# Attention block followed by routed low-rank mixture-of-experts feed-forward, with scatter

A Trainium2 kernel in Tile, and a series of changes to it. Each change is traced through the code, then its result is given.

The kernel runs attention and a feed-forward on eight 512-token blocks, routes each token to two of eight experts, and scatters the token rows into the DRAM buffer `rows` by kind of expert pair. Eight 512-row windows named in `ORDER` are then loaded by `prepare`, run through a shared SwiGLU with low-rank expert terms by `experts`, and normalised and scattered into `out` by `end`. Each piece is a Python generator wrapped in `Stream`; a planner with a modelled clock picks which one issues next, and inside `tc.manual_schedule` the four compute engines keep the order so written. Gates such as `routed`, `moe` and `ended` keep a stream from issuing before the tiles and slots it needs are accounted for. If a window lacks tokens, `short` is raised and a final loop recomputes every block from `kept`.

## The inputs

The reference program's inputs, by name, type and shape:

~~~text
L0_attn_x: float32 [4, 1024, 256]
L0_attn_ln1_g: float32 [256]
L0_attn_ln1_b: float32 [256]
L0_attn_wq: float32 [256, 256]
L0_attn_wk: float32 [256, 256]
L0_attn_wv: float32 [256, 256]
L0_attn_wo: float32 [256, 256]
L0_attn_bo: float32 [256]
L0_attn_ln2_g: float32 [256]
L0_attn_ln2_b: float32 [256]
L0_attn_w_ff1: float32 [256, 1024]
L0_attn_b_ff1: float32 [1024]
L0_attn_w_ff2: float32 [1024, 256]
L0_attn_b_ff2: float32 [256]
L0_attn_w_d: float32 [256, 256]
L0_attn_b_d: float32 [256]
L0_ffn_norm_w: float32 [256]
L0_ffn_w1: float32 [1024, 256]
L0_ffn_w3: float32 [1024, 256]
L0_ffn_w2: float32 [256, 1024]
L0_ffn_gate_w: float32 [8, 256]
L0_ffn_a1: float32 [8, 16, 256]
L0_ffn_b1: float32 [8, 1024, 16]
L0_ffn_a3: float32 [8, 16, 256]
L0_ffn_b3: float32 [8, 1024, 16]
L0_ffn_a2: float32 [8, 16, 1024]
L0_ffn_b2: float32 [8, 256, 16]
~~~

## The kernel

This version passes the check below. Parts that the changes do not touch are left out, as marked.

~~~python
from contextlib import ExitStack
import concourse.bass as bass
import concourse.tile as tile
from concourse import mybir
from concourse.masks import make_identity, make_upper_triangular
from concourse._compat import with_exitstack
F32 = mybir.dt.float32
U32 = mybir.dt.uint32
I32 = mybir.dt.int32
AF = mybir.ActivationFunctionType
ALU = mybir.AluOpType
AX = mybir.AxisListType
P = 128
D = 256
DC = D // P
HEADS, DH = 4, 64
FF = 1024
FC = FF // P
E, R = 8, 16
SCALING = 2.0
QK_SCALE = DH ** -0.25
NB, NTOK = 4, 1024
TB = 4
BLK = TB * P
BPB = NTOK // BLK
NBLK = NB * BPB
HALF = P // 2
QUOTA = (4 * BLK, BLK, BLK)
REST = sum(QUOTA)
ROWS = REST + NBLK * BLK - min(QUOTA) + P
RW = 262
R_LO, R_HI, R_W, R_ID, R_SC, R_SH = range(D, D + 6)
ORDER = (
    ("LU", 0, 1, (512, 0, 0)), ("LU", 512, 3, (1024, 256, 256)), ("H", 2048, 3, (0, 0, 0)),
    ("LU", 1024, 5, (1536, 0, 0)), ("LU", 1536, 7, QUOTA), ("G", 3072, 7, (0, 0, 0)),
    ("H", 2560, 7, (0, 0, 0)), ("G", 3584, 7, (0, 0, 0)),
)
V_LN1G, V_LN1B, V_LN2G, V_LN2B, V_BFF2, V_NORM, V_BFF1 = 0, 2, 4, 6, 8, 10, 12
@with_exitstack
def sandwich_kernel(
# ... lines 41 to 62 left out
):
    nc = tc.nc
    PSUM = bass.MemoryType.PSUM
    wp = ctx.enter_context(tc.tile_pool(name="wp", bufs=1))
    sm = ctx.enter_context(tc.tile_pool(name="sm", bufs=2))
    xp = ctx.enter_context(tc.tile_pool(name="xp", bufs=3))
    sp = ctx.enter_context(tc.tile_pool(name="sp", bufs=2))
    bp = ctx.enter_context(tc.tile_pool(name="bp", bufs=1))
    big = ctx.enter_context(tc.tile_pool(name="big", bufs=2))
    qp = ctx.enter_context(tc.tile_pool(name="qp", bufs=2))
    mp1 = ctx.enter_context(tc.tile_pool(name="mp1", bufs=1))
    mp2 = ctx.enter_context(tc.tile_pool(name="mp2", bufs=2))
    ps = ctx.enter_context(tc.tile_pool(name="ps", bufs=2, space=PSUM))
    phh = ctx.enter_context(tc.tile_pool(name="phh", bufs=2, space=PSUM))
    pyy = ctx.enter_context(tc.tile_pool(name="pyy", bufs=1, space=PSUM))
    dr = ctx.enter_context(tc.tile_pool(name="dr", bufs=1, space=bass.MemoryType.DRAM))
    rows = dr.tile([ROWS, RW], F32, tag="rows", name="rows")
    kept = dr.tile([NBLK * BLK, RW], F32, tag="kept", name="kept")
    ident = wp.tile([P, P], F32, tag="ident", name="ident")
    make_identity(nc, ident)
    ones = wp.tile([P, P], F32, tag="ones", name="ones")
    nc.gpsimd.memset(ones, 1.0)
    neghalf = wp.tile([P, 2 * TB], F32, tag="neghalf", name="neghalf")
    nc.gpsimd.memset(neghalf, -0.5)
    eidx = wp.tile([P, E, R], F32, tag="eidx", name="eidx")
# ... lines 88 to 92 left out
    before = wp.tile([P, P], F32, tag="before", name="before")
    make_upper_triangular(nc, before, 1.0, diag=False)
    quota = wp.tile([P, 3, TB], F32, tag="quota", name="quota")
    second = wp.tile([P, 3, TB], F32, tag="second", name="second")
    origin = wp.tile([P, 3, TB], F32, tag="origin", name="origin")
# ... lines 98 to 101 left out
    full = wp.tile([P, 2 * BPB, 3], F32, tag="full", name="full")
# ... lines 103 to 106 left out
    count = wp.tile([P, 3], F32, tag="count", name="count")
    short = wp.tile([P, 3], F32, tag="short", name="short")
    nc.gpsimd.memset(count, 0.0)
    nc.gpsimd.memset(short, 0.0)
    number = wp.tile([P, TB], F32, tag="number", name="number")
    nc.gpsimd.iota(number, pattern=[[1, TB]], base=0, channel_multiplier=TB,
                   allow_small_or_imprecise_dtypes=True)
    flank = wp.tile([P, 2], F32, tag="flank", name="flank")
# ... lines 115 to 119 left out
    for c in range(DC):
        t = wp.tile([P, P], F32, tag=f"cbd{c}", name=f"cbd{c}")
# ... lines 122 to 124 left out
    def tokens(ap, i):
        return ap[i * BLK : (i + 1) * BLK, :].rearrange("(p t) d -> p t d", t=TB)
    def load_x(i):
        xt = xp.tile([P, TB, RW], F32, tag="x", name=f"x_{i}")
        nc.sync.dma_start(out=xt[:, :, 0:D], in_=tokens(x, i))
        xts[i] = xt
    def load_w(eng, src, shape, name, pattern=None, **kw):
        t = wp.tile(shape, F32, tag=name, name=name)
        eng.dma_start(out=t, in_=src.rearrange(pattern, **kw) if pattern else src)
        return t
# ... lines 135 to 141 left out
    wff2_s = mp1.tile([P, FC, D], F32, tag="actA", name="wff2_s")
# ... lines 143 to 155 left out
    free = {"V": 0.0, "A": 0.0, "G": 0.0}
    pe, idle = [0.0], [0.0]
    slots, last = [0.0, 0.0], [0]
    def now():
        return pe[0] / 2400.0 + idle[0]
    def plan(engine, cost, after):
        free[engine] = max(free[engine], now(), after) + cost
        return free[engine] + 0.1
    def V(cost, after=0.0):
        return plan("V", cost, after)
    def A(cost, after=0.0):
        return plan("A", cost, after)
    def G(cost, after=0.0):
        return plan("G", cost, after)
    def calm():
        return free["V"] - 0.5
    def psum(name):
        last[0] = slots.index(min(slots))
        slots[last[0]] = 1e9
        return ps.tile([P, BLK], F32, tag="ps", name=name)
    def read_out(end, slot=None):
        slots[last[0] if slot is None else slot] = end
        return end
    def blk(shape, tag, name):
        return bp.tile(shape, F32, tag=tag, name=name)
    def small(shape, tag, name, bufs=None):
        return sm.tile(shape, F32, tag=tag, name=name, **({"bufs": bufs} if bufs else {}))
    def mm(out_, lhsT, rhs, start, stop, **kw):
        pe[0] += 4 * max(rhs.shape[-1], 64) * min(lhsT.shape[0], lhsT.shape[-1], P) // P
        nc.tensor.matmul(out_, lhsT=lhsT, rhs=rhs, start=start, stop=stop, **kw)
    def flip(out_, in_):
        pe[0] += 2 * P
        nc.tensor.transpose(out_, in_, ident)
    def vcol(v, c):
        return vec[:, v + c : v + c + 1]
    def tiles(name):
        return (small([P, TB, 6], "st", f"st_{name}", 6),
                small([P, TB, 2], f"mv{name[:2]}", f"mv_{name}", 5))
    def stats(t, st, mv, js, after=0.0):
        for j in js:
            nc.vector.bn_stats(out=st[:, j, :], in_=t[:, j, 0:D])
            nc.vector.bn_aggr(out=mv[:, j, :], in_=st[:, j, :])
            end = V(0.57, after)
        return end
    def rsqrt(mv, eps, name, after=0.0):
        a = small([P, TB], "rsa", f"rsa_{name}", 6)
        r = small([P, TB], "rs", f"rs_{name}", 6)
        nc.vector.tensor_scalar(a, mv[:, :, 1], eps, None, ALU.add)
        nc.gpsimd.tensor_tensor(r, a, neghalf[:, 0:TB], ALU.pow)
        return a, r, G(1.0, V(0.15, after))
    def rsqrt2(mv, eps, eps2, name, tag, after=0.0):
        a = small([P, 2, TB], "r2a", f"r2a_{name}", 4)
        q = small([P, TB], "r2q", f"r2q_{name}", 4)
        r = small([P, 2, TB], tag, f"r2_{name}", 6)
        nc.vector.tensor_scalar(a[:, 0, :], mv[:, :, 1], eps, None, ALU.add)
        nc.vector.reciprocal(q, a[:, 0, :])
        nc.vector.tensor_tensor(q, q, mv[:, :, 1], ALU.mult)
        nc.vector.tensor_scalar(a[:, 1, :], q, eps2, None, ALU.add)
        nc.gpsimd.tensor_tensor(
            r.rearrange("p a t -> p (a t)"), a.rearrange("p a t -> p (a t)"), neghalf, ALU.pow
        )
        return r, G(1.0, V(0.6, after))
    def less_mean(mv, r, name):
        m = small([P, TB], "lm", f"lm_{name}", 6)
        nc.vector.scalar_tensor_tensor(m, mv[:, :, 0], -1.0, r, ALU.mult, ALU.mult)
        return m, V(0.15)
# ... lines 222 to 237 left out
    def transposed(src, name, evacuate):
        for c in range(DC):
            pt = psum(f"pt_{name}_{c}")
            for j in range(TB):
                flip(pt[:, j * P : (j + 1) * P], src[:, j, c * P : (c + 1) * P])
            evacuate(c, pt)
            end = read_out(A(0.6, now() + 0.2))
            yield end if c == DC - 1 else 0.0
    wff2d_s = wp.tile([P, FC, D], F32, tag="wff2d", name="wff2d")
    bff1_s = wp.tile([P, FC], F32, tag="bff1", name="bff1")
    cs_s = wp.tile([P, D], F32, tag="cs", name="cs")
# ... lines 249 to 269 left out
    def prepare_ff():
        wff2T = mp1.tile([P, DC, FF], F32, tag="actB", name="wff2T")
# ... lines 272 to 315 left out
    def front(b):
        z_t = big.tile([P, BPB * TB, D], F32, tag="big", name=f"z_{b}")
        k_t = big.tile([P, DC, NTOK], F32, tag="big", name=f"k_{b}")
# ... lines 319 to 339 left out
        def softmax(q_t, i):
# ... lines 341 to 348 left out
            qT = qp.tile([P, DC, BLK], F32, tag="qT", name=f"qT_{i}")
            qTs[i] = qT
            def to_q(c, pt):
                nc.scalar.copy(qT[:, c, :], pt)
# ... lines 353 to 357 left out
            def to_h(c, pt):
                nc.scalar.activation(
                    hT[:, c, :], pt, AF.Identity, bias=vcol(V_LN1B, c), scale=vcol(V_LN1G, c)
                )
# ... lines 362 to 427 left out
        zk = mix = mp1.tile([P, DC, D], F32, tag="mix", name=f"mix_{b}")
# ... lines 429 to 462 left out
    def middle(i):
        xt, qT, mix = xts[i], qTs[i], mixes[i // BPB]
        mv, r = norms[i]
        x1 = mp1.tile([P, TB, D], F32, tag="copy", name=f"x1_{i}") if i == 1 else blk([P, TB, D], "q", f"x1_{i}")
# ... lines 467 to 491 left out
        def to_h2(c, pt):
            nc.scalar.copy(h2T[:, c, :], pt)
# ... lines 494 to 498 left out
        gs = [big.tile([P, FC // 2, BLK], F32, tag="big", name=f"g_{i}_{h}") for h in range(2)]
# ... lines 500 to 553 left out
        yield from route(i, y)
    def normed(dst, row, end):
        ends = []
        for j in range(TB):
            sc, sh = row[:, j, R_SC : R_SC + 1], row[:, j, R_SH : R_SH + 1]
            if j % 2 == 0:
                nc.vector.tensor_scalar(dst[:, j, :], row[:, j, 0:D], sc, sh, ALU.mult, ALU.add)
                ends.append(V(0.41, end))
            else:
                nc.scalar.activation(dst[:, j, :], row[:, j, 0:D], AF.Identity, bias=sh, scale=sc)
                ends.append(A(0.4, end))
        return max(ends)
    routed = {}
    def route(i, t):
# ... lines 568 to 570 left out
        for c in range(DC):
# ... lines 572 to 574 left out
            gT = mp2.tile([P, BLK], F32, tag="gT", name=f"gT_{i}_{c}")
# ... lines 576 to 590 left out
        at = sm.tile([P, TB, 8], U32, tag="at", name=f"at_{i}")
        for j in range(TB):
            nc.vector.max(out=top[:, j, :], in_=lg[:, j, :])
            nc.vector.max_index(out=at[:, j, :], in_max=top[:, j, :], in_values=lg[:, j, :])
            V(0.3)
        yield calm()
        th = small([P, TB], "den", f"den_{i}")
        nc.vector.tensor_tensor(th, top[:, :, 1], top[:, :, 0], ALU.subtract)
        nc.scalar.activation(th, th, AF.Tanh, scale=0.5)
        d = A(0.2, V(0.15))
        atf = small([P, TB, 8], "atf", f"atf_{i}")
        nc.vector.tensor_copy(atf, at)
        e0, e1, lo, hi = atf[:, :, 0], atf[:, :, 1], xt[:, :, R_LO], xt[:, :, R_HI]
        nc.vector.tensor_tensor(lo, e0, e1, ALU.min)
        nc.vector.tensor_tensor(hi, e0, e1, ALU.max)
        kind = small([P, 3, TB], "kind", f"kind_{i}")
        nc.vector.tensor_scalar(kind[:, 2, :], lo, E / 2, None, ALU.is_ge)
        nc.vector.tensor_scalar(kind[:, 1, :], hi, E / 2, None, ALU.is_lt)
        nc.vector.tensor_tensor(kind[:, 0, :], kind[:, 1, :], kind[:, 2, :], ALU.add)
        nc.vector.tensor_scalar(kind[:, 0, :], kind[:, 0, :], -1.0, 1.0, ALU.mult, ALU.add)
        e = V(1.1)
        sg = small([P, TB], "sg", f"sg_{i}")
        nc.vector.tensor_tensor(sg, e1, e0, ALU.is_gt)
        nc.vector.tensor_scalar(sg, sg, 0.5, None, ALU.subtract)
        nc.vector.tensor_tensor(sg, sg, th, ALU.mult)
        nc.vector.tensor_scalar(xt[:, :, R_W], sg, 0.5, None, ALU.add)
        nc.vector.tensor_scalar(xt[:, :, R_ID], number, float(i * BLK), None, ALU.add)
        V(0.75, d)
        yield e
        pr = psum(f"pr_{i}")
        kf = kind.rearrange("p c t -> p (c t)")
        mm(pr[:, 0 : 3 * TB], before, kf, True, False, skip_group_check=True)
        mm(pr[:, 3 * TB : 6 * TB], ones, kf, False, True, skip_group_check=True)
        pc = small([P, 6 * TB], "pc", f"pc_{i}")
        nc.vector.tensor_copy(pc, pr[:, 0 : 6 * TB])
        read_out(V(0.15, now() + 0.2))
        yield calm()
        rank = small([P, 3, TB], "rank", f"rank_{i}")
        for j in range(TB):
            nc.vector.tensor_tensor(rank[:, :, j], pc[:, j : 3 * TB : TB], count, ALU.add)
            nc.vector.tensor_tensor(count, count, pc[:, 3 * TB + j : 6 * TB : TB], ALU.add)
        V(1.2)
        for k, (after, _) in enumerate(wants):
            if after == i:
                lack = small([P, 3], "lack", f"lack_{i}")
                nc.vector.tensor_tensor(lack, count, full[:, k, :], ALU.is_lt)
                nc.vector.tensor_tensor(short, short, lack, ALU.max)
                V(0.3)
        yield calm()
        row = small([P, 3, TB], "row", f"row_{i}")
        nc.vector.tensor_tensor(row, rank, second, ALU.is_ge)
        nc.vector.scalar_tensor_tensor(row, row, 256.0, rank, ALU.mult, ALU.add)
        nc.vector.tensor_tensor(row, row, origin, ALU.add)
        over = small([P, 3, TB], "over", f"over_{i}")
        past = small([P, 3, TB], "past", f"past_{i}")
        nc.vector.tensor_tensor(over, rank, quota, ALU.is_ge)
        nc.vector.tensor_tensor(past, rank, quota, ALU.subtract)
        nc.vector.tensor_scalar(past, past, 0.0, None, ALU.max)
        rest = small([P, TB], "rest", f"rest_{i}")
        nc.vector.tensor_reduce(rest, past.rearrange("p c t -> p t c"), AX.X, ALU.add)
        nc.vector.tensor_scalar(rest, rest, float(REST), None, ALU.add)
        nc.vector.tensor_tensor(past, rest.unsqueeze(1).to_broadcast([P, 3, TB]), row, ALU.subtract)
        nc.vector.tensor_tensor(past, past, over, ALU.mult)
        nc.vector.tensor_tensor(row, row, past, ALU.add)
        nc.vector.tensor_tensor(row, row, kind, ALU.mult)
        nc.vector.tensor_reduce(rest, row.rearrange("p c t -> p t c"), AX.X, ALU.add)
        to = sm.tile([P, TB], I32, tag="to", name=f"to_{i}")
        nc.vector.tensor_copy(to, rest)
        yield V(2.1)
        for j in range(TB):
            scatter(rows, to[:, j : j + 1], xt[:, j, :], ROWS - 1, "rows")
        nc.sync.dma_start(out=tokens(kept, i), in_=xt)
        routed[i] = G(4.5) + 3.0
    def scatter(dst, at, src, last_row, group):
        ins = nc.gpsimd.indirect_dma_start(
            out=dst[:, :], out_offset=bass.IndirectOffsetOnAxis(ap=at, axis=0), in_=src,
            in_offset=None, bounds_check=last_row, oob_is_err=False,
        ).ins
        if group in groups:
            tc.declare_no_dep(ins, group=group, reason="no two of these rows are the same")
        groups.add(group)
        tc.add_to_no_dep_group(group, ins)
    groups = set()
    moe, taken, ended = {}, set(), set()
    def prepare(n, kind, src):
        row = sp.tile([P, TB, RW], F32, tag="row", name=f"row_{n}")
        nc.sync.dma_start(out=row, in_=src)
        yield now() + 3.0
        u0 = mp2.tile([P, 2, BLK], F32, tag="u0", name=f"u0_{n}")
        t = u0.rearrange("p a n -> p (a n)").rearrange("p (t d) -> p t d", d=D)
        e = normed(t, row, 0.0)
        to = sm.tile([P, TB], I32, tag="back", name=f"back_{n}")
        nc.vector.tensor_scalar(to, row[:, :, R_ID], 0.0, NBLK * BLK - 1.0, ALU.max, ALU.min)
        V(0.15)
        yield e
        tT = mp2.tile([P, DC, BLK], F32, tag="tT", name=f"tT_{n}")
        def to_t(c, pt):
            nc.scalar.activation(tT[:, c, :], pt, AF.Copy, scale=vcol(V_NORM, c))
        yield from transposed(t, f"s{n}", to_t)
        yield calm()
        m0 = mp2.tile([P, BLK], F32, tag="m0", name=f"m0_{n}")
        m1 = mp2.tile([P, BLK], F32, tag="m1", name=f"m1_{n}")
        wt = mp2.tile([P, BLK], F32, tag="wt", name=f"wt_{n}")
        sel = mp1.tile([P, TB, P], F32, tag="sel0", name=f"sel_{n}")
        if kind == "LU":
            for j in range(TB):
                nc.vector.tensor_tensor(
                    sel[:, j, :].rearrange("p (h r) -> p h r", h=2), eidx_h,
                    row[:, j, R_LO : R_HI + 1].unsqueeze(2).to_broadcast([P, 2, HALF]),
                    ALU.is_equal,
                )
                e = V(0.24)
        elif kind == "H":
            for k in range(2):
                for j in range(2):
                    nc.vector.tensor_tensor(
                        sel[:, 2 * k + j, :].rearrange("p (h r) -> p h r", h=2), eidx_h,
                        row[:, j : TB : 2, R_LO + k : R_LO + k + 1].to_broadcast([P, 2, HALF]),
                        ALU.is_equal,
                    )
                    e = V(0.24)
        else:
            nc.vector.tensor_tensor(
                sel, eidx_b, row[:, :, R_LO : R_LO + 1].to_broadcast([P, TB, P]), ALU.is_equal
            )
            e = V(0.69)
# ... lines 717 to 723 left out
        if kind == "G":
            sel = mp1.tile([P, TB, P], F32, tag="sel0", name=f"sel1_{n}")
# ... lines 726 to 759 left out
        elif kind == "H":
            dm = mp1.tile([P, BLK], F32, tag="sel0", name=f"dm_{n}")
# ... lines 762 to 782 left out
        else:
            dm = mp1.tile([P, BLK], F32, tag="sel0", name=f"dm_{n}")
            nc.vector.tensor_tensor(dm, m1, m0, ALU.subtract)
            V(0.69)
            us.append(mp1.tile([P, 2, BLK], F32, tag="u1", name=f"u1_{n}"))
            for a in range(2):
                pu = psum(f"pu_{n}_{a}")
                for c in range(DC):
                    mm(pu, a13_s[:, c, a * P : (a + 1) * P], tT[:, c, :], c == 0, c == DC - 1)
                nc.vector.tensor_tensor(us[a][:, 0, :], pu, m0, ALU.mult)
                nc.vector.tensor_tensor(us[a][:, 1, :], pu, dm, ALU.mult)
                e = read_out(V(1.38, now() + 0.2))
                yield 0.0
        moe[n] = (row, to, tT, m0, m1, wt, us, e)
    W13 = ((w1_s, b1_s), (w3_s, b3_s))
    def experts(n, kind):
        row, to, tT, m0, m1, wt, us, ready = moe[n]
        halves = [mp1.tile([P, FC // 2, BLK], F32, tag=t, name=f"{t}_{n}") for t in ("actA", "actB")]
        low, high = slice(0, HALF), slice(HALF, P)
        HB = BLK // 2
        py = pyy.tile([P, 2, BLK], F32, tag="py", name=f"py_{n}")
        def new(tag, name):
            return mp2.tile([P, BLK], F32, tag=tag, name=f"{name}_{n}")
        def two(ap):
            return ap.rearrange("p (h n) -> p h n", h=2)
        def base(f):
            ph = phh.tile([P, 2, BLK], F32, tag="ph", name=f"ph_{n}_{f}")
            fs = slice(f * P, (f + 1) * P)
            for a, (w, _) in enumerate(W13):
                for c in range(DC):
                    if kind == "H":
                        for h in range(2):
                            mm(ph[:, h, a * HB : (a + 1) * HB], w[:, c, fs],
                               tT[:, c, h * HB : (h + 1) * HB], a == 0 and c == 0, False,
                               skip_group_check=True)
                    else:
                        mm(ph[:, a, :], w[:, c, fs], tT[:, c, :], c == 0,
                           kind == "LU" and c == DC - 1)
            return ph
        def swiglu(h1, h3, th, act, after):
            nc.scalar.activation(th, h1, AF.Tanh, scale=0.5)
            e = A(0.6, after)
            nc.vector.scalar_tensor_tensor(th, th, 1.0, h1, ALU.add, ALU.mult)
            nc.vector.tensor_tensor(act, th, h3, ALU.mult)
            return V(1.38, e)
        def inner(f, k, ph):
            fs = slice(f * P, (f + 1) * P)
            act = new(f"act{k}", f"act{k}_{f}")
            th = new("th", f"th{k}_{f}")
            if kind == "G":
                for a, (_, bw) in enumerate(W13):
                    mm(ph[:, a, :], bw[:, fs], us[a][:, k, :], False, True,
                       **({"skip_group_check": True} if k else {}))
                return act, swiglu(ph[:, 0, :], ph[:, 1, :], th, act, now() + 0.2)
            for a, (_, bw) in enumerate(W13):
                for h, r in enumerate((low, high)):
                    mm(ph[:, h, a * HB : (a + 1) * HB], bw[r, fs],
                       us[0][r, k, a * HB : (a + 1) * HB], False, a == 1, skip_group_check=True)
            return act, swiglu(ph[:, :, 0:HB], ph[:, :, HB:BLK], two(th), two(act), now() + 0.2)
        def down(f, acts):
            if kind == "G":
                for k in range(2):
                    mm(py[:, k, :], a2_s[:, f, :], acts[k], f == 0, f == FC - 1)
                return
            for k in range(2):
                for h, r in enumerate((low, high)):
                    mm(py[r, 0, k * HB : (k + 1) * HB], a2_s[:, f, r],
                       acts[k][:, h * HB : (h + 1) * HB], f == 0 and k == 0,
                       f == FC - 1 and k == 1, skip_group_check=True)
        def mixed(f, acts, e):
            ac = halves[f // 4][:, f % 4, :]
            nc.gpsimd.tensor_tensor(ac, acts[1], acts[0], ALU.subtract)
            nc.gpsimd.tensor_tensor(ac, ac, wt, ALU.mult)
            nc.gpsimd.tensor_tensor(ac, ac, acts[0], ALU.add)
            G(3.8, e)
        def halved(f, ph, bc):
            fs = slice(f * P, (f + 1) * P)
            for a, (_, bw) in enumerate(W13):
                mm(ph[:, a, :], bw[low, fs], us[0][low, a, :], False, True, skip_group_check=True)
                mm(py[:, a, :], bw[high, fs], us[0][high, a, :], True, True)
            at = now() + 0.2
            acts = [new(f"act{k}", f"act{k}_{f}") for k in range(2)]
            e = swiglu(ph[:, 0, :], ph[:, 1, :], new("th", f"th0_{f}"), acts[0], at)
            nc.vector.tensor_tensor(py, py, bc, ALU.add)
            e = V(1.22)
            return acts, swiglu(py[:, 0, :], py[:, 1, :], new("th", f"th1_{f}"), acts[1], e)
        def copied(f, ph):
            bc = mp1.tile([P, 2, BLK], F32, tag="copy", name=f"copy_{n}_{f}")
            nc.scalar.copy(bc, ph)
            return bc, A(1.1, now() + 0.2)
        def down_lu(f, acts):
            pa = psum(f"pya_{n}_{f}")
            for k, r in enumerate((low, high)):
                mm(pa[r, :], a2_s[:, f, r], acts[k], True, True)
            if f == 0:
                nc.vector.tensor_copy(yacc, pa)
            else:
                nc.vector.tensor_tensor(yacc, yacc, pa, ALU.add)
            return read_out(V(0.69, now() + 0.2))
        ph = base(0)
        if kind == "LU":
            yacc = mp1.tile([P, BLK], F32, tag="yacc", name=f"yacc_{n}")
            bc, e = copied(0, ph)
            yield max(ready, e)
            for f in range(FC):
                acts, ea = halved(f, ph, bc)
                if f:
                    down_lu(f - 1, pend)
                mixed(f, acts, ea)
                pend = acts
                if f < FC - 1:
                    ph = base(f + 1)
                    bc, e = copied(f + 1, ph)
                    yield max(e, ea - 2.0)
            e = ea
        else:
            yield ready
            pend = None
            for f in range(FC):
                a0, e = inner(f, 0, ph)
                nxt = base(f + 1) if f < FC - 1 else None
                yield e
                a1, e = inner(f, 1, ph)
                if f:
                    down(f - 1, pend)
                pend, ph = (a0, a1), nxt
                mixed(f, pend, e)
                yield 0.0
        o = tT.rearrange("p c n -> p (c n)").rearrange("p (t d) -> p t d", d=D)
        po = phh.tile([P, 2, BLK], F32, tag="ph", name=f"po_{n}")
        def share(j):
            return po[:, j // 2, j % 2 * D : (j % 2 + 1) * D]
        def up(j, f):
            mm(share(j), halves[f // 4][:, f % 4, j * P : (j + 1) * P], w2_s[:, f, :],
               j % 2 == 0 and f == 0, False, skip_group_check=True)
        def finish(jj):
            for j in (jj, jj + 1):
                if kind == "H":
                    r = high if jj else low
                    mm(share(j), ym[r, (j - jj) * P : (j - jj + 1) * P], b2_s[r, :], False,
                       j % 2 == 1, skip_group_check=True)
                else:
                    mm(share(j), ym[:, j * P : (j + 1) * P], b2_s, False, j % 2 == 1,
                       skip_group_check=True)
            nc.scalar.activation(
                o[:, jj : jj + 2, :].rearrange("p t d -> p (t d)"), po[:, jj // 2, :], AF.Copy,
                scale=0.5,
            )
            A(0.6, now() + 0.2)
        def end(jj, m):
            st = small([P, TB, 6], "st", f"st_o_{n}_{jj}", 6)
            mv = small([P, TB, 2], "mvo", f"mv_o_{n}_{jj}", 4)
            a = small([P, TB], "rsa", f"rsa_o_{n}_{jj}", 6)
            r = small([P, TB], "rs", f"rs_o_{n}_{jj}", 6)
            for j in range(m):
                nc.vector.bn_stats(out=st[:, j, :], in_=o[:, jj + j, :])
                nc.vector.bn_aggr(out=mv[:, j, :], in_=st[:, j, :])
                V(0.57, free["A"])
                if j == 1 and m == TB:
                    yield calm()
            nc.vector.tensor_scalar(a[:, 0:m], mv[:, 0:m, 1], 1e-5, None, ALU.add)
            nc.gpsimd.tensor_tensor(r[:, 0:m], a[:, 0:m], neghalf[:, 0:m], ALU.pow)
            yield G(1.0, V(0.15))
            lm = small([P, TB], "lm", f"lm_o_{n}_{jj}", 6)
            nc.vector.scalar_tensor_tensor(
                lm[:, 0:m], mv[:, 0:m, 0], -1.0, r[:, 0:m], ALU.mult, ALU.mult
            )
            e = V(0.15)
            for j in range(m):
                if m == TB or j % 2:
                    nc.scalar.activation(
                        o[:, jj + j, :], o[:, jj + j, :], AF.Identity, bias=lm[:, j : j + 1],
                        scale=r[:, j : j + 1],
                    )
                    ee = A(0.4, e)
                else:
                    nc.vector.tensor_scalar(
                        o[:, jj + j, :], o[:, jj + j, :], r[:, j : j + 1], lm[:, j : j + 1],
                        ALU.mult, ALU.add,
                    )
                    ee = V(0.41, e)
            yield ee
            if m == TB:
                nc.gpsimd.tensor_tensor(o, o, row[:, :, 0:D], ALU.add)
                G(2.4)
            else:
                nc.vector.tensor_tensor(
                    o[:, jj : jj + m, :], o[:, jj : jj + m, :], row[:, jj : jj + m, 0:D], ALU.add
                )
                V(0.65)
            for j in range(jj, jj + m):
                scatter(out, to[:, j : j + 1], o[:, j, :], NBLK * BLK - 1, "out")
                G(1.1)
            if jj + m == TB:
                ended.add(n)
            yield 0.0
        for j in range(2):
            for f in range(FC - 1):
                up(j, f)
            yield 0.0
        yield e
        ym = new("th", "ym")
        if kind == "LU":
            e = down_lu(FC - 1, pend)
            nc.vector.tensor_tensor(ym, yacc, m1, ALU.mult)
            e = V(0.69)
        else:
            down(FC - 1, pend)
            y1 = new("th", "ym1")
            if kind == "H":
                m, w, w0 = HB, m1[:, 0:HB], m0[:, 0:HB]
                w1_, p0, p1 = m0[:, HB:BLK], py[:, 0, 0:HB], py[:, 0, HB:BLK]
            else:
                m, w, w0, w1_, p0, p1 = BLK, wt, m0, m1, py[:, 0, :], py[:, 1, :]
            y0, y1 = ym[:, 0:m], y1[:, 0:m]
            nc.vector.tensor_tensor(y0, p0, w0, ALU.mult)
# ... lines 999 to 1006 left out
            up(2, f)
        yield e
        finish(0)
        final = n == len(ORDER) - 1
        if final:
            closing.append(Stream(always, 0.0, lambda: end(0, 2)))
        for f in range(FC):
            up(3, f)
        finish(2)
        closing.append(Stream(always, 0.0, lambda: end(2, 2) if final else end(0, TB)))
    FRONT, BLOCK, PREPARE, EXPERTS = 27.4, 38.0, 5.0, {"LU": 68.0, "H": 70.0, "G": 83.6}
    closing = []
    class Stream:
        def __init__(self, may, cost, *gs):
            self.steps = (h for g in gs for h in g())
            self.may, self.left = may, cost
            self.ready, self.done = 0.0, False
        def can(self):
            if self.done or not self.may() or min(slots) > now() + 0.2:
                return False
            self.may = always
            return self.ready <= now()
        def step(self):
            began = now()
            h = next(self.steps, None)
            took = now() - began
            self.left -= took
            if h is None:
                self.done, self.left = True, 0.0
            elif callable(h):
                self.may = h
            else:
                self.ready = h
            return took
    def always():
        return True
    EN = mybir.EngineType
    with tc.manual_schedule(engines={EN.PE, EN.DVE, EN.Activation, EN.Pool}):
        fronts = [
            Stream(lambda b=b: b == 0 or b * BPB - 1 in fed, FRONT,
                   *([prepare_attn] if b == 0 else []), lambda b=b: front(b))
            for b in range(NB)
        ]
        once = Stream(always, 0.0, prepare_ff)
        blocks = [
            Stream(lambda n=n: n // BPB in mixes and (n < 2 or n - 1 in begun), BLOCK,
                   lambda n=n: middle(n))
            for n in range(NBLK)
        ]
        ready = [
            Stream(lambda n=n, after=after: after in routed and now() >= routed[after]
                   and (n == 0 or n - 1 in moe) and (n < 2 or n - 2 in ended), PREPARE,
                   lambda n=n, kind=kind, at=at: prepare(
                       n, kind,
                       rows[at : at + BLK, :].rearrange("(t p) d -> p t d", p=P)))
            for n, (kind, at, after, _) in enumerate(ORDER)
        ]
        def sides():
            yield from closing
            yield from ready
            for n in range(NBLK):
                if n % BPB == 0:
                    yield fronts[n // BPB]
                yield blocks[n]
            yield once
        def side():
            return next((s for s in sides() if s.can()), None)
        def wait(main=None):
            at = [s.ready for s in [*sides(), *([main] if main else [])] if not s.done]
            at += [min(slots) - 0.2, *routed.values()]
            idle[0] += max(min((t for t in at if t > now()), default=now()) - now(), 0.05)
        for n, (kind, _, after, _) in enumerate(ORDER):
            while not ready[n].done:
                s = side()
                if s:
                    s.step()
                else:
                    wait()
            main, credit = Stream(always, EXPERTS[kind], lambda: experts(n, kind)), 0.0
            while not main.done:
                s = side() if credit >= 0.0 or main.ready > now() else None
                if s:
                    credit -= s.step()
                elif main.ready <= now():
                    rest = sum(s.left for s in fronts + blocks if not s.done)
                    left = main.left + sum(
                        EXPERTS[k] for k, _, m, _ in ORDER[n + 1 :] if m < NBLK - 1
                    )
                    rate = rest / max(left, 5.0)
                    if n + 1 < len(ORDER) and not ready[n + 1].done:
                        need = ORDER[n + 1][2]
                        rate = max(rate, (PREPARE + sum(
                            s.left for s in fronts[: need // BPB + 1] + blocks[: need + 1]
                            if not s.done
                        )) / max(main.left - 25.0, 5.0))
                    credit = min(credit, 3.0) + rate * main.step()
                else:
                    wait(main)
        for s in closing:
            while not s.done:
                s.step()
    flag = sm.tile([P, 1], F32, tag="flag", name="flag")
    nc.vector.tensor_reduce(flag, short, AX.X, ALU.max)
    flag_i = sm.tile([P, 1], I32, tag="flag_i", name="flag_i")
    nc.vector.tensor_copy(flag_i, flag)
    lacking = nc.values_load(flag_i[0:1, 0:1], min_val=0, max_val=1)
    with tc.If(lacking > 0):
        with tc.For_i(0, NBLK, 1) as i:
            groups.clear()
            closing.clear()
            for _ in prepare("all", "G", kept[bass.ds(i * BLK, BLK), :].rearrange(
                    "(t p) d -> p t d", p=P)):
                pass
            for _ in experts("all", "G"):
                pass
            for s in closing:
                while not s.done:
                    s.step()
_VECS = ["attn_ln1_g", "attn_ln1_b", "attn_ln2_g", "attn_ln2_b", "attn_b_ff2", "ffn_norm_w", "attn_b_ff1"]
def kernel(**inputs):
# ... lines 1127 to 1131 left out
    g = {n[3:]: _np.asarray(v) for n, v in inputs.items()}
    shape = g["attn_x"].shape
    laid = {
        "x": g["attn_x"].reshape(NB * NTOK, D),
# ... lines 1136 to 1156 left out
    for name, a in laid.items():
        a = _np.ascontiguousarray(a)
        arrays[f"in_{name}_dram"] = a
        args.append(nc.dram_tensor(f"in_{name}_dram", a.shape, _mybir.dt.from_np(a.dtype), kind="ExternalInput").ap())
    args.append(nc.dram_tensor("out_0_dram", (NB * NTOK, D), F32, kind="ExternalOutput").ap())
# ... lines 1162 to 1166 left out
~~~

## The check

Each version is built for the chip and then run in the instruction-level simulator with its race detector on. The run must end, and the outputs must be finite and agree with the reference within bounds. A version can fail by a data race (a PSUM bank conflict among them), a semaphore race, a deadlock, NaN or inf, wrong values, a read of memory that it has not written, or a refusal by the build. The simulator fills memory that was never written with NaN and refuses most reads of bytes that still belong to an earlier tile. Tile gives a tile its slot at its first write; tiles of one tag take their slots in the order in which the code first writes them, while other ready work may be reordered; a deadlock over slots is found when the kernel is built.

## Change 1, to the kernel above

~~~diff
--- before.py
+++ after.py
@@ -680,7 +680,7 @@
         t = u0.rearrange("p a n -> p (a n)").rearrange("p (t d) -> p t d", d=D)
         e = normed(t, row, 0.0)
         to = sm.tile([P, TB], I32, tag="back", name=f"back_{n}")
-        nc.vector.tensor_scalar(to, row[:, :, R_ID], 0.0, NBLK * BLK - 1.0, ALU.max, ALU.min)
+        nc.vector.tensor_scalar(to, row[:, :, R_ID], 0.0, float(NBLK * BLK), ALU.max, ALU.min)
         V(0.15)
         yield e
         tT = mp2.tile([P, DC, BLK], F32, tag="tT", name=f"tT_{n}")
~~~

The change raises the upper clamp on the row index `to`, which `prepare` computes from `R_ID`, from `NBLK * BLK - 1` to `NBLK * BLK`. Two things are to be checked: whether `scatter` into `out` writes nothing for an index equal to `NBLK * BLK`, and whether every real token's `R_ID` still reaches `to` as its own row of `out`.

`scatter(out, to[:, j : j + 1], o[:, j, :], NBLK * BLK - 1, "out")` passes 4095 as `last_row`, which becomes `bounds_check`, with `oob_is_err=False`. `NBLK * BLK` is 8 × 512 = 4096, and `out` has `NB * NTOK` = 4096 rows, numbered 0 to 4095. An index of 4096 exceeds the check by one, so its row is dropped without an error.

`number` is an iota with `channel_multiplier=TB`, so it holds 4p + t, and `R_ID` is `number` plus `i * BLK`. `tokens` splits a block as `"(p t) d -> p t d"`, so token (p, t) of block i is row 512i + 4p + t, the same number, at most 7 × 512 + 511 = 4095. `scatter` moves whole rows of `xt`, so the id travels with its token into `row`. The `max` with 0 and the `min` with 4096 leave 0 to 4095 unchanged, and such integers are exact in fp32. `to` and `o` share position (p, j), so each token returns to its own row.

Verdict: it passes the check.

Result: the version passed the check.

## Change 2, to the kernel above

~~~diff
--- before.py
+++ after.py
@@ -28,7 +28,7 @@
 QUOTA = (4 * BLK, BLK, BLK)
 REST = sum(QUOTA)
 ROWS = REST + NBLK * BLK - min(QUOTA) + P
-RW = 262
+RW = 264
 R_LO, R_HI, R_W, R_ID, R_SC, R_SH = range(D, D + 6)
 ORDER = (
     ("LU", 0, 1, (512, 0, 0)), ("LU", 512, 3, (1024, 256, 256)), ("H", 2048, 3, (0, 0, 0)),
@@ -181,7 +181,7 @@
     def small(shape, tag, name, bufs=None):
         return sm.tile(shape, F32, tag=tag, name=name, **({"bufs": bufs} if bufs else {}))
     def mm(out_, lhsT, rhs, start, stop, **kw):
-        pe[0] += 4 * max(rhs.shape[-1], 64) * min(lhsT.shape[0], lhsT.shape[-1], P) // P
+        pe[0] += 4 * max(rhs.shape[-1], 64)
         nc.tensor.matmul(out_, lhsT=lhsT, rhs=rhs, start=start, stop=stop, **kw)
     def flip(out_, in_):
         pe[0] += 2 * P
@@ -621,15 +621,18 @@
         kf = kind.rearrange("p c t -> p (c t)")
         mm(pr[:, 0 : 3 * TB], before, kf, True, False, skip_group_check=True)
         mm(pr[:, 3 * TB : 6 * TB], ones, kf, False, True, skip_group_check=True)
-        pc = small([P, 6 * TB], "pc", f"pc_{i}")
-        nc.vector.tensor_copy(pc, pr[:, 0 : 6 * TB])
-        read_out(V(0.15, now() + 0.2))
+        yield now() + 0.3
         yield calm()
         rank = small([P, 3, TB], "rank", f"rank_{i}")
+        tot = small([P, 3, TB], "tot", f"tot_{i}")
+        nc.vector.tensor_copy(tot.rearrange("p c t -> p (c t)"), pr[:, 3 * TB : 6 * TB])
         for j in range(TB):
-            nc.vector.tensor_tensor(rank[:, :, j], pc[:, j : 3 * TB : TB], count, ALU.add)
-            nc.vector.tensor_tensor(count, count, pc[:, 3 * TB + j : 6 * TB : TB], ALU.add)
-        V(1.2)
+            nc.vector.tensor_tensor(
+                rank[:, :, j], pr[:, 0 : 3 * TB].rearrange("p (c t) -> p c t", t=TB)[:, :, j], count,
+                ALU.add,
+            )
+            nc.vector.tensor_tensor(count, count, tot[:, :, j], ALU.add)
+        read_out(V(1.35))
         for k, (after, _) in enumerate(wants):
             if after == i:
                 lack = small([P, 3], "lack", f"lack_{i}")
@@ -680,7 +683,7 @@
         t = u0.rearrange("p a n -> p (a n)").rearrange("p (t d) -> p t d", d=D)
         e = normed(t, row, 0.0)
         to = sm.tile([P, TB], I32, tag="back", name=f"back_{n}")
-        nc.vector.tensor_scalar(to, row[:, :, R_ID], 0.0, NBLK * BLK - 1.0, ALU.max, ALU.min)
+        nc.vector.tensor_copy(to, row[:, :, R_ID])
         V(0.15)
         yield e
         tT = mp2.tile([P, DC, BLK], F32, tag="tT", name=f"tT_{n}")
@@ -816,8 +819,7 @@
                                tT[:, c, h * HB : (h + 1) * HB], a == 0 and c == 0, False,
                                skip_group_check=True)
                     else:
-                        mm(ph[:, a, :], w[:, c, fs], tT[:, c, :], c == 0,
-                           kind == "LU" and c == DC - 1)
+                        mm(ph[:, a, :], w[:, c, fs], tT[:, c, :], c == 0, False)
             return ph
         def swiglu(h1, h3, th, act, after):
             nc.scalar.activation(th, h1, AF.Tanh, scale=0.5)
@@ -973,8 +975,6 @@
             for j in range(jj, jj + m):
                 scatter(out, to[:, j : j + 1], o[:, j, :], NBLK * BLK - 1, "out")
                 G(1.1)
-            if jj + m == TB:
-                ended.add(n)
             yield 0.0
         for j in range(2):
             for f in range(FC - 1):
@@ -1013,6 +1013,7 @@
         for f in range(FC):
             up(3, f)
         finish(2)
+        ended.add(n)
         closing.append(Stream(always, 0.0, lambda: end(2, 2) if final else end(0, TB)))
     FRONT, BLOCK, PREPARE, EXPERTS = 27.4, 38.0, 5.0, {"LU": 68.0, "H": 70.0, "G": 83.6}
     closing = []
~~~

The change widens `RW` to 264, recosts `mm`, reads `pr` in place, unclamps `to`, clears a stop flag in `base`, and moves `ended.add(n)` before `end` is queued. Two things are to be checked: whether every column of `xt` that `scatter` and the `kept` store read has been written, and whether `prepare(n + 2)` reuses the `row` and `back` slots only after `end` of `n` has read them.

`load_x` fills columns 0 to 255 and `R_LO` to `R_SH` name 256 to 261. At `RW = 264`, columns 262 and 263 have no name, yet `scatter` reads `xt[:, j, :]` whole. That is a fault, and the cleared stop flag leaves `copied` reading an open group, but both could matter only at execution. Slots are settled earlier, in the build.

Tag `row` has 2 slots. When `experts(4)` returns, `ended` holds 4 while its `end(0, TB)` is only queued. The first step of `end` yields `calm()`, at least 1.4 µs ahead. `prepare(6)` needs block 7, which n = 4 already awaited, and 5 in `moe`, which `prepare(5)` sets while `experts(4)` runs, so it issues its load with both slots held by n = 4 and 5. `base(0)` of `experts(5)` advances the clock 3.4 µs; `end` takes its second step, then `normed` of n = 6 is issued.

On VectorE `normed` waits for the load, the load for n = 4's slot, the slot for `nc.gpsimd.tensor_tensor(o, o, row[:, :, 0:D], ALU.add)`, and that add for `lm`, queued on VectorE behind `normed`. The circle is closed.

Verdict: it deadlocks.

Result: the version deadlocked.

~~~text
DeadlockException: Deadlock detected!
Tile row_6_5488 (needed by I-5489, InstDMACopy from kernel.py::680) is waiting for a slot of tag 'row' of pool 'sp' (bufs=2); all of that tag's slots are held by row_4_5091, row_5_5143.
If the tiles on a line above must be live at the same time, raise bufs= for their tag or give some of them another tag.
  line 1163, in kernel: with _tile.TileContext(nc) as tc:
~~~

## Change 3, on top of change 1

This one passes the check and is taken as given; later changes start from it.

~~~diff
--- before.py
+++ after.py
@@ -621,15 +621,18 @@
         kf = kind.rearrange("p c t -> p (c t)")
         mm(pr[:, 0 : 3 * TB], before, kf, True, False, skip_group_check=True)
         mm(pr[:, 3 * TB : 6 * TB], ones, kf, False, True, skip_group_check=True)
-        pc = small([P, 6 * TB], "pc", f"pc_{i}")
-        nc.vector.tensor_copy(pc, pr[:, 0 : 6 * TB])
-        read_out(V(0.15, now() + 0.2))
+        yield now() + 0.3
         yield calm()
         rank = small([P, 3, TB], "rank", f"rank_{i}")
+        tot = small([P, 3, TB], "tot", f"tot_{i}")
+        nc.vector.tensor_copy(tot.rearrange("p c t -> p (c t)"), pr[:, 3 * TB : 6 * TB])
         for j in range(TB):
-            nc.vector.tensor_tensor(rank[:, :, j], pc[:, j : 3 * TB : TB], count, ALU.add)
-            nc.vector.tensor_tensor(count, count, pc[:, 3 * TB + j : 6 * TB : TB], ALU.add)
-        V(1.2)
+            nc.vector.tensor_tensor(
+                rank[:, :, j], pr[:, 0 : 3 * TB].rearrange("p (c t) -> p c t", t=TB)[:, :, j], count,
+                ALU.add,
+            )
+            nc.vector.tensor_tensor(count, count, tot[:, :, j], ALU.add)
+        read_out(V(1.35))
         for k, (after, _) in enumerate(wants):
             if after == i:
                 lack = small([P, 3], "lack", f"lack_{i}")
~~~

## Change 4, on top of change 3

~~~diff
--- before.py
+++ after.py
@@ -683,7 +683,7 @@
         t = u0.rearrange("p a n -> p (a n)").rearrange("p (t d) -> p t d", d=D)
         e = normed(t, row, 0.0)
         to = sm.tile([P, TB], I32, tag="back", name=f"back_{n}")
-        nc.vector.tensor_scalar(to, row[:, :, R_ID], 0.0, float(NBLK * BLK), ALU.max, ALU.min)
+        nc.vector.tensor_copy(to, row[:, :, R_ID])
         V(0.15)
         yield e
         tT = mp2.tile([P, DC, BLK], F32, tag="tT", name=f"tT_{n}")
~~~

The change replaces the clamp that produced the index tile `to` in `prepare` with a plain converting copy of `R_ID`. Two things are to be checked: whether `R_ID` in every row that `prepare` loads has been written with a value that converts to a valid index, and whether `scatter` leaves `out` untouched for any index outside 0 to `NBLK * BLK - 1`.

`scatter(rows, to[:, j : j + 1], xt[:, j, :], ROWS - 1, "rows")` stores all 262 columns of a token together, so a filled row always carries `R_ID`, which is `number` plus `i * BLK`: a whole number from 0 to 7 × 512 + 511 = 4095. The eight windows of `ORDER` start 512 apart and span rows 0 to 4095, and 8 × 4 scatters deliver 8 × 512 tokens. A window that lacks tokens raises `short`, and the final loop redoes every block from `kept`, where whole `xt` tiles are stored. The copy reads exactly the words that the clamp read in a version that passed, so none of them is unwritten. Such integers convert exactly, as in `nc.vector.tensor_copy(to, rest)`.

For `out` the check is `last_row` = 4095 with `oob_is_err=False`, so a larger index writes nothing. The lines do not show what a negative index does, but no written row gives one, since `number` and `i * BLK` are never below 0. On 0 to 4095 the clamp to 0 and 4096 was the identity, so `to` holds the same indices. `V(0.15)` still stands, so the streams keep their order.

Verdict: it passes the check.

Result: the version passed the check.

## Change 5, on top of change 3

~~~diff
--- before.py
+++ after.py
@@ -28,7 +28,7 @@
 QUOTA = (4 * BLK, BLK, BLK)
 REST = sum(QUOTA)
 ROWS = REST + NBLK * BLK - min(QUOTA) + P
-RW = 262
+RW = 264
 R_LO, R_HI, R_W, R_ID, R_SC, R_SH = range(D, D + 6)
 ORDER = (
     ("LU", 0, 1, (512, 0, 0)), ("LU", 512, 3, (1024, 256, 256)), ("H", 2048, 3, (0, 0, 0)),
@@ -181,7 +181,7 @@
     def small(shape, tag, name, bufs=None):
         return sm.tile(shape, F32, tag=tag, name=name, **({"bufs": bufs} if bufs else {}))
     def mm(out_, lhsT, rhs, start, stop, **kw):
-        pe[0] += 4 * max(rhs.shape[-1], 64) * min(lhsT.shape[0], lhsT.shape[-1], P) // P
+        pe[0] += 4 * max(rhs.shape[-1], 64)
         nc.tensor.matmul(out_, lhsT=lhsT, rhs=rhs, start=start, stop=stop, **kw)
     def flip(out_, in_):
         pe[0] += 2 * P
@@ -865,10 +865,18 @@
                 mm(py[:, a, :], bw[high, fs], us[0][high, a, :], True, True)
             at = now() + 0.2
             acts = [new(f"act{k}", f"act{k}_{f}") for k in range(2)]
-            e = swiglu(ph[:, 0, :], ph[:, 1, :], new("th", f"th0_{f}"), acts[0], at)
+            ths = [new("th", f"th{k}_{f}") for k in range(2)]
+            nc.scalar.activation(ths[0], ph[:, 0, :], AF.Tanh, scale=0.5)
+            e0 = A(0.6, at)
             nc.vector.tensor_tensor(py, py, bc, ALU.add)
-            e = V(1.22)
-            return acts, swiglu(py[:, 0, :], py[:, 1, :], new("th", f"th1_{f}"), acts[1], e)
+            e1 = V(1.22, at)
+            nc.scalar.activation(ths[1], py[:, 0, :], AF.Tanh, scale=0.5)
+            e1 = A(0.6, e1)
+            for h, th, act, e in ((ph, ths[0], acts[0], e0), (py, ths[1], acts[1], e1)):
+                nc.vector.scalar_tensor_tensor(th, th, 1.0, h[:, 0, :], ALU.add, ALU.mult)
+                nc.vector.tensor_tensor(act, th, h[:, 1, :], ALU.mult)
+                e = V(1.38, e)
+            return acts, e
         def copied(f, ph):
             bc = mp1.tile([P, 2, BLK], F32, tag="copy", name=f"copy_{n}_{f}")
             nc.scalar.copy(bc, ph)
~~~

The change widens `RW` to 264, removes the size factor from the planner's cost in `mm`, and reorders `halved` so that both tanh activations precede the products. Two things are to be checked: whether every column of `xt` that `scatter` and the `kept` store read has been written, and whether both `th` tiles and both `acts` can take their slots in the new instruction order.

`xt` is `[P, TB, RW]`. `load_x` writes `xt[:, :, 0:D]`, columns 0 to 255, and `range(D, D + 6)` names 256 to 261 for the routing fields, ending at `R_SH`. With `RW = 264` the tile gains columns 262 and 263, which no name covers: 2 × 4 words in each of 128 partitions. In block 0, `scatter(rows, to[:, j : j + 1], xt[:, j, :], ROWS - 1, "rows")` reads all 264 columns of `x_0`, and the store to `kept` does too. The simulator refuses that read of unwritten words. A chip would carry two unused words per row along, since the named fields that `prepare` takes end at 261.

Tag `th` has 2 slots in `mp2`, first written by the two tanh activations. For `f` above 0 their previous holders are last read by the products of `f - 1`, earlier on VectorE. `act0` and `act1` have 2 slots each; the holders from `f - 2` are read by `mixed(f - 2)` and `down_lu(f - 2, pend)`, both issued before `halved(f)`. That order holds, so the unwritten columns decide.

Verdict: it reads memory that it has not written, or goes out of bounds.

Result: the version read memory that it had not written, or went out of bounds.

~~~text
RuntimeError: Attempt to read data for sbuf tensor x_0_158 (id: 21) accessed memory that's partially uninitialized
~~~
